# A change to a kernel

A Trainium2 kernel in raw Bass. Each change is traced through the code before it is run; then its result is given, and at the end why.

## The inputs

From the reference program:

~~~python
kernel_name = 'mk_decoder_postln_d1_seqx_r8_197fe4'
~~~

The reference program's inputs, by name, type and shape:

~~~text
x: float32 [16, 56, 256]
ctx_1024: float32 [16, 1500, 128]
L0_attn_Wq: float32 [16, 256, 16]
L0_attn_bq: float32 [16, 16]
L0_attn_Wk: float32 [16, 256, 16]
L0_attn_bk: float32 [16, 16]
L0_attn_Wv: float32 [16, 256, 16]
L0_attn_bv: float32 [16, 16]
L0_attn_Wo: float32 [256, 256]
L0_attn_bo: float32 [256]
L0_xattn_Wq: float32 [256, 2048]
L0_xattn_Wk: float32 [128, 2048]
L0_xattn_Wv: float32 [128, 2048]
L0_xattn_Wo: float32 [2048, 256]
L0_xattn_gq: float32 [128]
L0_xattn_gk: float32 [128]
L0_ffn_proj1: float32 [1024, 256]
L0_ffn_proj1_bias: float32 [1024]
L0_ffn_proj2: float32 [256, 1024]
L0_ffn_proj2_bias: float32 [256]
L0_ffn_gate_w: float32 [256, 8]
~~~

## The kernel

This version passes the check below. Parts that the changes do not touch are left out, as marked.

~~~python
import concourse.bass as bass
from concourse import mybir
from contextlib import ExitStack
F32 = mybir.dt.float32
F32R = mybir.dt.float32r
ALU = mybir.AluOpType
ACT = mybir.ActivationFunctionType
AX = mybir.AxisListType
B, T, E = 16, 56, 256
C, SK = 128, 1500
NH, HD = 16, 16
XH, XD = 16, 128
FF = 1024
P = 128
TOK = B * T
NT = TOK // P
EC = E // P
KT = 12
KP = SK // KT
UH = 8
UW = UH * T
# ... lines 22 to 24 left out
def overlay(nc, name, shape, dt=F32):
    with nc.sbuf_tensor(name, shape, dt) as t:
        return t
# ... lines 28 to 31 left out
    return dve.scalar_tensor_tensor(y, y, gain, t, ALU.mult, ALU.mult)
def linker(dve, sem):
    n = [0]
    def link(ins):
        n[0] += 1
# ... lines 37 to 43 stand in the diff
            return ctx.enter_context(nc.sbuf_tensor(name, shape, dt))
        def sem(name):
            return ctx.enter_context(nc.semaphore(name))
        PAIRS = B // 2
        NP = 4
# ... lines 49 to 53 left out
        bo = sb("sa_bo", [P, E])
        causal = sb("sa_causal", [P, T])
        parity = sb("sa_parity", [P, 2])
        qT = sb("sa_qT", [P, EC, TOK + 8])
        kT2 = sb("sa_kT2", [P, EC, 2, TOK])
# ... lines 59 to 65 stand in the diff
        rmax = sb("sa_rmax", [P, NP, NH])
        rsum = sb("sa_rsum", [P, 2, NH])
        lna = sb("sa_lna", [P, NT])
        lnl = sb("sa_lnl", [P, NT])
        lny = sb("sa_lny", [P, NT])
        lnt = sb("sa_lnt", [P, NT])
        ps = ctx.enter_context(nc.psum_tensor("sa_ps", [P, 8, 512], F32))
        scratch = qo[:, :, :].rearrange("p h t -> p (h t)")
        xwvT = scratch[:, 0:XH * C].rearrange("p (h c) -> p h c", h=XH)
        xwo = scratch[:, XH * C:XH * (C + E)].rearrange("p (h e) -> p h e", h=XH)
        vo = scratch[:, XH * (C + E):XH * (C + 2 * E)]
        xwq = scratch[:, XH * (C + 2 * E):XH * (C + 2 * E) + EC * XH * XD]
        xq_hi = wk_parts[:, :, :].rearrange("p s n -> p (s n)")
        WQ_PART = EC * XH * XD // PAIRS
        FIRST_QUARTER = (0, 4)
# ... lines 81 to 104 left out
        def _(sp):
            sp.dma_start(wq[:, :, :], a.sa_wq.rearrange("(k p) n -> p k n", p=P)).then_inc(q_loaded, 16)
            for k in range(EC):
                sp.dma_start(xT[:, k, :], a.xT[k * P:(k + 1) * P, :]).then_inc(q_loaded, 16)
# ... lines 109 to 112 left out
            sp.dma_start(x_nat[:, :, :], a.x.rearrange("(n p) e -> p n e", p=P)).then_inc(x_loaded, 16)
# ... lines 114 to 120 left out
            sp.dma_start(a.vo.rearrange("p h e -> p (h e)")[:, 0:half], vo[:, 0:half]).then_inc(vo_stored, 16)
            sp.wait_ge(vo_ready, XH // 2)
            sp.dma_start(a.vo.rearrange("p h e -> p (h e)")[:, half:], vo[:, half:]).then_inc(vo_stored, 16)
        @block.gpsimd
        def _(pool):
            pool.memset(qT[:, :, TOK:TOK + 8], 0.0).then_inc(cleared, 1)
            pool.memset(vbd[:, :, :, :], 0.0).then_inc(cleared, 1)
            pool.memset(probs[:, :, :, :], 0.0).then_inc(cleared, 1)
            def shift(p):
                pr = probs[:, p % NP, :, 0:T]
                pool.wait_ge(max_ready, p + 1)
                pool.tensor_tensor(pr, pr, rmax[:, p % NP, :].unsqueeze(2).broadcast_to([P, NH, T]),
                                   ALU.subtract).then_inc(shifted, 1)
# ... lines 134 to 141 left out
            for p in range(PAIRS):
# ... lines 143 to 148 left out
                if p >= 5:
                    for n in ((0, 1, 2), (3, 4), (5, 6))[p - 5]:
                        pool.tensor_tensor(x_nat[:, n, :], x_nat[:, n, :], bo[:, :], ALU.add).then_inc(xb_ready, 1)
        @block.scalar
        def _(act):
            act.dma_start(bias[:, :, :], a.sa_bias).then_inc(bias_loaded, 16)
            act.dma_start(parity[:, :], a.parity).then_inc(bias_loaded, 16)
            act.dma_start(causal[:, :], a.causal).then_inc(bias_loaded, 16)
            act.dma_start(ident[:, :], a.ident).then_inc(ident_loaded, 16)
            act.dma_start(gains[:, :], a.gains).then_inc(ident_loaded, 16)
# ... lines 159 to 165 left out
            def take_v(m):
# ... lines 167 to 169 left out
                act.activation(vbd[0:T, 4 * m:4 * m + 4, :, 0:HD],
                               ps[0:T, m, :].rearrange("p (b g d) -> p b g d", b=4, d=HD),
                               ACT.Copy).then_inc(v_low, 1)
            def exp(p):
                pr = probs[:, p % NP, :, 0:T]
                act.wait_ge(shifted, p + 1)
                act.activation(pr, pr, ACT.Exp).then_inc(exped, 1)
            def take_pT(p):
# ... lines 178 to 180 left out
                act.activation(pT[:, p % 2, :, :], ps[:, 0:2, :].rearrange("p k (g q) -> p (k g) q", q=P),
                               ACT.Copy).then_inc(pT_ready, 1)
# ... lines 183 to 187 left out
            def take_vo(m):
                act.wait_ge(vo_mm, m + 1)
                act.activation(vo[:, m * 2 * E:(m + 1) * 2 * E], ps[:, 6 + m % 2, :], ACT.Copy).then_inc(vo_ready, 1)
            def table(g):
# ... lines 192 to 195 left out
                act.activation(lny[:, tiles], lnl[:, tiles], ACT.Exp, scale=-0.5).then_inc(ln_est, 1)
            def x1T_high(n):
                act.wait_ge(x1T_mm, n + 1)
                act.activation(x1T_hi[:, :, n * P:(n + 1) * P],
                               ps[:, n % 4, 0:EC * P].rearrange("p (k t) -> p k t", k=EC),
                               ACT.Copy).then_inc(hi_ready, 1)
# ... lines 202 to 206 left out
            for p in range(PAIRS):
# ... lines 208 to 212 left out
                if p in FIRST_QUARTER:
                    part = slice(p * WQ_PART, (p + 1) * WQ_PART)
                    act.activation(xq_hi[:, part], xwq[:, part], ACT.Copy).then_inc(xq_hi_ready, 1)
# ... lines 216 to 231 left out
        def _(dve):
# ... lines 233 to 249 left out
            def head_rows(p):
# ... lines 251 to 263 left out
                dve.tensor_reduce(rmax[:, p % NP, :], probs[:, p % NP, :, 0:T], AX.X, ALU.max).then_inc(max_ready, 1)
# ... lines 265 to 280 left out
            def normalise(g):
# ... lines 282 to 285 left out
                for n in range(*GROUPS[g]):
                    dve.tensor_scalar(z[:, n, :], z[:, n, :], mv[:, n, 0:1], lny[:, n:n + 1],
                                      ALU.subtract, ALU.mult).then_inc(x1_ready, 1)
            def x1T_low(n):
                dve.wait_ge(hi_ready, n + 1)
                dve.tensor_tensor(x1T_lo[:, :, n * P:(n + 1) * P],
                                  ps[:, n % 4, 0:EC * P].rearrange("p (k t) -> p k t", k=EC),
                                  x1T_hi[:, :, n * P:(n + 1) * P].bitcast(F32), ALU.subtract).then_inc(lo_ready, 1)
# ... lines 294 to 298 left out
            for p in range(PAIRS):
# ... lines 300 to 303 left out
                if p >= PAIRS - 2:
                    i = p - (PAIRS - 2)
                    part = slice(FIRST_QUARTER[i] * WQ_PART, (FIRST_QUARTER[i] + 1) * WQ_PART)
# ... lines 307 to 444 left out
def query_path(nc, a, ident, gains, x1T_hi, x1T_lo, qo, wk_parts, xq_lo, wk_in, ctxT_in, wk_loaded, ctxT_loaded,
               x_nat, vo_stored):
    ctx = ExitStack()
    with ctx:
        def sb(name, shape, dt=F32):
            return ctx.enter_context(nc.sbuf_tensor(name, shape, dt))
        def sem(name):
            return ctx.enter_context(nc.semaphore(name))
# ... lines 453 to 457 left out
        WQ_PART = QH * XD
        PART_AT = {0: 1, 1: 5, 3: 2, 4: 6, 6: 3, 7: 7}
# ... lines 460 to 495 left out
        def _(sp):
# ... lines 497 to 500 left out
            sp.dma_start(a.x1.rearrange("(n p) e -> p n e", p=P), x_nat[:, :, :]).then_inc(x1_stored, 16)
            sp.dma_start(wk_in, a.xk_w).then_inc(wk_loaded, 16)
            for b in range(2):
                sp.dma_start(ctxT_in[:, b, :, :].rearrange("c t p -> c (t p)"), a.ctxT[b]
                             ).then_inc(ctxT_loaded[b], 16)
            sp.wait_ge(x1_stored, 16)
            sp.wait_ge(vo_stored, 32)
# ... lines 508 to 546 left out
        def _(pool):
            pool.memset(c15[:, :], 1.5).then_inc(c15_set, 1)
            pool.wait_ge(c15_set, 1)
            for v in range(V):
# ... lines 551 to 556 left out
                pool.tensor_tensor(rt[:, i, :], c15[:, :].broadcast_to([P, QH]), rt[:, i, :], ALU.subtract).then_inc(newton, 1)
                pool.wait_ge(newton, 3 * v + 3)
                pool.tensor_tensor(rs[:, i, :], rs[:, i, :], rt[:, i, :], ALU.mult).then_inc(rs_ready, 1)
                if v in PART_AT:
                    part = slice(PART_AT[v] * WQ_PART, (PART_AT[v] + 1) * WQ_PART)
# ... lines 562 to 565 left out
        def _(act):
            act.wait_ge(gains_ready, 1)
            for v in range(LAST):
# ... lines 569 to 573 left out
                if TURN_LAG <= v < V + TURN_LAG:
# ... lines 575 to 579 left out
                    act.activation(qhT[:, quarter % 2, :, n * P:(n + 1) * P],
                                   ps[:, 4 + w % 2, :].rearrange("p (g t) -> p g t", g=QH),
                                   ACT.Copy, scale=gqk[:, 0:1]).then_inc(qhT_ready, 1)
                if v < V:
# ... lines 584 to 586 left out
                    act.activation(rs[:, v % 2, :], lg[:, v % 2, :], ACT.Exp, scale=-0.5).then_inc(table_ready, 1)
                if v in PART_AT:
                    part = slice(PART_AT[v] * WQ_PART, (PART_AT[v] + 1) * WQ_PART)
                    act.activation(xq_hi[:, part], xwq[:, part], ACT.Copy).then_inc(wq_hi_ready, 1)
                for m in products_at(v):
                    if m == 0:
                        act.wait_ge(vo_stored, 32)
                    if m % 2 == 0:
                        act.wait_ge(qp_mm, m + 1)
                        act.activation(q_prime(m), ps[:, 6, 0:UW], ACT.Copy).then_inc(qp_taken[0], 1)
        @block.vector
        def _(dve):
            link = linker(dve, dve_chain)
            dve.tensor_tensor(gqk[:, :], gains[:, 0:1], gains[:, 1:2], ALU.mult).then_inc(gains_ready, 1)
            for v in range(LAST):
# ... lines 602 to 615 left out
                for m in products_at(v):
                    if m == 0:
                        dve.wait_ge(vo_stored, 32)
# ... lines 619 to 621 left out
class Phase:
    def __init__(self, b=None, pair=None, i=0):
        self.b, self.pair, self.i = b, pair, i
    def shift(self, n):
        return Phase(self.b + n) if self.pair is None else Phase(None, self.pair, self.i + n)
    def at(self, per_phase, const):
        if self.pair is None:
            return per_phase * self.b + const
        return self.pair * (2 * per_phase) + (per_phase * self.i + const)
    def parity(self):
        return (self.i if self.b is None else self.b) % 2
    def within(self, first, last):
        return self.b is None or first <= self.b <= last
    def tokens(self):
        start = self.at(T, 0)
        return slice(start, start + T) if self.pair is None else bass.ds(start, T)
def each_phase(eng, body, loop_end):
# ... lines 639 to 643 left out
    for b in range(loop_end, B + 1):
        body(Phase(b))
def wait(eng, s, value):
    if not isinstance(value, int) or value > 0:
        eng.wait_ge(s, value)
STEPS = 2 * KT
SHIFT_LAG = KT + 2
EXP_LAG = SHIFT_LAG + 1
# ... lines 652 to 661 stand in the diff
HALF = 0.5 * XD ** -0.5
QW = UW // QC
MAX_TURN, MAX_SPREAD = 1, 2
def pos_s(ph, j):
    h, t = divmod(j, KT)
    if ph.b is not None:
        u = 2 * ph.b + h
        return KT * u + t + (u - 2 + (t > TD) if u >= 2 else 0)
    return ph.at(2 * (KT + 1), (KT + 1) * h + t - 2 + (t > TD))
def pos_d(ph, h):
    if ph.b is not None:
        u = 2 * ph.b + h
        return min(KT * u + TD + 1, STEPS * B) + u - 2
    return ph.at(2 * (KT + 1), (KT + 1) * h + TD - 1)
def bank_s(ph, j):
    h, t = divmod(j, KT)
    return pos_s(ph, j) % 2 if ph.b is not None else (h + t + (t > TD)) % 2
def bank_d(ph, h):
    return pos_d(ph, h) % 2 if ph.b is not None else (h + TD + 1) % 2
def closes(ph, j):
    return j % KT == (TD_LAST if ph.b == B and j >= KT else TD) and (
        ph.b is None or 2 <= 2 * ph.b + j // KT <= 2 * B + 1)
def splits_den(ph, j):
    return j >= 0 and ph.b != B and j % KT == TD - 2 and closes(ph, j + 2)
def lagged(ph, j, lag):
    y = j - lag
    return y if ph.b is None or 0 <= STEPS * ph.b + y < STEPS * B else None
def ended_half(ph, h):
    return ph.b is None or 1 <= 2 * ph.b + h <= 2 * B
def lagged_pair(ph, j, lag):
    y = lagged(ph, j, lag)
    return y if y is not None and y % 2 == 0 else None
# ... lines 694 to 705 stand in the diff
    return [divmod(i, XH) for i in range(first, last)]
def vector_heads(ph):
    return UH if ph.b == -1 else WH
def split_at(ph, j):
    if j % 4 or not ph.within(-1, 14):
        return None
# ... lines 712 to 718 stand in the diff
        def sb(name, shape, dt=F32):
            return ctx.enter_context(nc.sbuf_tensor(name, shape, dt))
        def sem(name):
# ... lines 722 to 728 stand in the diff
        sq = sb("xa_sq", [KP, 2, WH * XD])
        cmax = sb("xa_cmax", [P, UW])
        den_hi = sb("xa_den_hi", [KP, UW], F32R)
        gmax = sb("xa_gmax", [KP, 2, UW])
        den2 = sb("xa_den2", [KP, 2, UW])
        den_lo = overlay(nc, "xa_den_lo", [KP, UW], F32R)
# ... lines 735 to 743 left out
        ident = sb("xa_ident", [P, P], F32R)
        ident_in = probs[:, NPR - 1, 0:P]
# ... lines 746 to 748 left out
        s_ps = ctx.enter_context(nc.psum_tensor("xa_s_ps", [P, 2, 512], F32))
        o_ps = ctx.enter_context(nc.psum_tensor("xa_o_ps", [P, 2, 512], F32))
        def score_slot(j):
            return scores[0:KP, j % STEPS, :, :].rearrange("p h q -> p (h q)")
        def score_pair(y):
# ... lines 754 to 759 stand in the diff
            if ph.b == -1:
                return scores[0:KP, KT + 4 * (j % 2):KT + 4 * (j % 2) + 3, :, :].rearrange("p s h q -> p (s h q)")[:, 0:UH * XD]
            return sq[:, j % 2, :]
        wk_hi_ready, wk_lo_ready, ones_set = (
            sem("xa_wk_hi_ready"), sem("xa_wk_lo_ready"), sem("xa_ones_set"))
        nat_loaded = [sem(f"xa_nat_loaded{i}") for i in range(2)]
        part_loaded = [[sem(f"xa_part_loaded{i}_{c}") for c in range(KT // 2)] for i in range(2)]
        hi_ready, lo_ready = sem("xa_hi_ready"), sem("xa_lo_ready")
        qhi_ready, qlo_ready = sem("xa_qhi_ready"), sem("xa_qlo_ready")
        k_done, squared, summed = sem("xa_k_done"), sem("xa_squared"), sem("xa_summed")
        mean_ready, ln_ready, table_ready, rk_ready = (
# ... lines 771 to 776 stand in the diff
        max_done, gmax_ready = sem("xa_max_done"), sem("xa_gmax_ready")
        ident_loaded, ident_ready = sem("xa_ident_loaded"), sem("xa_ident_ready")
        max_turned, qmax_ready, max_spread = sem("xa_max_turned"), sem("xa_qmax_ready"), sem("xa_max_spread")
        shift_done, exp_done, den_done, pv_done = (
            sem("xa_shift_done"), sem("xa_exp_done"), sem("xa_den_done"), sem("xa_pv_done"))
        o_taken = sem("xa_o_taken")
        block = ctx.enter_context(nc.Block())
        def nat_loads(ph):
            return 16 * (ph.b // 2 + 1) if ph.b is not None else ph.pair * 16 + 16 * (ph.i // 2 + 1)
        @block.sync
        def _(sp):
            def load_part(ph, c):
                sp.wait_ge(s_done, pos_s(ph, KT + 2 * c + 1) + 1)
                to = ph.shift(2)
                src = a.ctxT[to.b] if to.b is not None else a.ctxT[bass.ds(to.at(1, 0), 1)].rearrange("o c k -> (o c) k")
                sp.dma_start(ctxT_in[:, to.parity(), 2 * c:2 * c + 2, :].rearrange("c t p -> c (t p)"),
                             src[:, 2 * c * KP:(2 * c + 2) * KP]).then_inc(part_loaded[to.parity()][c], 16)
            def load_nat(ph):
                src = a.ctx[ph.b].rearrange("(p t) c -> p (t c)", t=KT) if ph.b is not None else \
                    a.ctx[bass.ds(ph.at(1, 0), 1)].rearrange("o (p t) c -> (o p) (t c)", t=KT)
                sp.dma_start(ctx_nat[:, ph.parity(), :, :].rearrange("p t c -> p (t c)"), src
# ... lines 798 to 810 stand in the diff
                    sp.dma_start(vo[:, :, :], a.vo).then_inc(vo_loaded, 16)
                if ph.b == B:
                    sp.wait_ge(s_done, pos_s(Phase(B - 1), STEPS - 1) + 1)
                    sp.dma_start(late.w1[:, :, :], a.w1T.rearrange("(k p) f -> p k f", p=P)).then_inc(late.w1_loaded, 16)
                    sp.dma_start(late.x1[:, :, :], a.x1.rearrange("(n p) e -> p n e", p=P)).then_inc(late.x1_loaded, 16)
                    sp.dma_start(late.ident[:, :], a.ident).then_inc(late.x1_loaded, 16)
                    sp.dma_start(late.b1[:, :], a.b1).then_inc(late.b_loaded, 16)
                    sp.dma_start(late.b2[:, :], a.b2.partition_broadcast(P)).then_inc(late.b_loaded, 16)
                    sp.wait_ge(pv_done, STEPS * (B - 1))
                    sp.dma_start(late.w2[:, :, :], a.w2T.rearrange("(k p) e -> p k e", p=P)).then_inc(late.w2_loaded, 16)
            sp.dma_start(ident_in, a.ident).then_inc(ident_loaded, 16)
            each_phase(sp, body, 12)
        @block.gpsimd
        def _(pool):
# ... lines 825 to 827 left out
            def q_low(ph, h):
                pool.wait_ge(qhi_ready, ph.at(2, h + 1))
                pool.tensor_tensor(q_lo[:, h, :, :], qo[:, UH * h:UH * h + UH, ph.tokens()],
                                   q_hi[:, h, :, :].bitcast(F32), ALU.subtract).then_inc(qlo_ready, 1)
            def split_low(ph, c):
                i = ph.parity()
                pool.wait_ge(hi_ready, ph.at(KT // 2, c + 1))
                pool.tensor_tensor(ctxT_lo[:, i, 2 * c:2 * c + 2, :], ctxT_in[:, i, 2 * c:2 * c + 2, :],
                                   ctxT_hi[:, i, 2 * c:2 * c + 2, :].bitcast(F32), ALU.subtract).then_inc(lo_ready, 1)
            def refine_rk(ph, ahead, g):
                n = 3 if ahead else 2
                rk_g = rk[:, ph.shift(ahead).parity(), g, :]
# ... lines 840 to 844 left out
                pool.tensor_tensor(nt[:, :, :], c15[:, :].unsqueeze(2).broadcast_to([KP, KT // 2, XH]), nt[:, :, :],
                                   ALU.subtract).then_inc(newton, 1)
# ... lines 847 to 849 left out
            def body(ph):
                if ph.b == -1:
                    q_low(Phase(0), 0)
                for j in range(STEPS):
                    h, t = divmod(j, KT)
                    if splits_den(ph, j - 1):
                        pool.wait_ge(den_hi_ready, ph.at(2, h - 1))
                        pool.tensor_tensor(den_lo[:, :], den[:, :], den_hi[:, :].bitcast(F32), ALU.subtract
                                           ).then_inc(den_lo_ready, 1)
                    if split_at(ph, j):
                        ahead, c = split_at(ph, j)
                        split_low(ph.shift(ahead), c)
                    for step, ahead, g in ((13, 1, slice(0, 6)), (1, 0, slice(6, 12))):
# ... lines 863 to 871 stand in the diff
                    if y is not None and y % KT:
                        wait(pool, exp_done, ph.at(STEPS, y + 2))
                        if y % KT == 2:
                            wait(pool, den_done, ph.at(2 * ADDS, ADDS * (y // KT)))
                            so_far = probs_pair(y - 2)
                        else:
                            wait(pool, den_done, ph.at(2 * ADDS, ADDS * (y // KT) + y % KT // 2 - 1))
                            so_far = den2[:, :, :]
                        pool.tensor_tensor(den2[:, :, :], probs_pair(y), so_far, ALU.add).then_inc(den_done, 1)
                    y = lagged_pair(ph, j, FOLD_LAG)
                    if y is not None and y % KT == KT - 2:
                        before = Phase(ph.b, ph.pair, ph.i) if h else ph.shift(-1)
                        if before.b is None or 2 * before.b + 1 - h >= 2:
# ... lines 885 to 890 stand in the diff
        @block.scalar
        def _(act):
            def q_high(ph, h):
                act.activation(q_hi[:, h, :, :], qo[:, UH * h:UH * h + UH, ph.tokens()], ACT.Copy
                               ).then_inc(qhi_ready, 1)
            def split_high(ph, c):
                i = ph.parity()
                if ph.within(0, 1) and ph.b is not None:
                    act.wait_ge(ctxT_loaded[i], 16)
                else:
                    act.wait_ge(part_loaded[i][c], 16 * (ph.b // 2) if ph.b is not None else
                                ph.pair * 16 + 16 * (ph.i // 2))
                if ph.within(2, B):
                    act.wait_ge(s_done, pos_s(ph.shift(-2), KT + 2 * c + 1) + 1)
                act.activation(ctxT_hi[:, i, 2 * c:2 * c + 2, :], ctxT_in[:, i, 2 * c:2 * c + 2, :],
                               ACT.Copy).then_inc(hi_ready, 1)
            def body(ph):
                for j in range(STEPS):
# ... lines 909 to 912 left out
                    if ph.within(-1, 14):
                        wait(act, k_done, ph.at(2 * STEPS, 2 * STEPS + 2 * j + 1))
                        wait(act, summed, ph.at(STEPS, STEPS + j - 1))
                        act.activation(squares(ph, j)[:, 0:4 * XD], k_ps[0:KP, (2 * j) % 3, :], ACT.Square
                                       ).then_inc(squared, 1)
                    if t == MAX_SPREAD and ended_half(ph, h):
                        act.wait_ge(max_spread, ph.at(2, h))
                        wait(act, shift_done, ph.at(STEPS, KT * (h - 2)))
                        act.activation(gmax[:, 1 - h, :], o_ps[0:KP, 1 - h, 0:UW], ACT.Copy
                                       ).then_inc(gmax_ready, 1)
                    if closes(ph, j):
                        n = ph.at(2, h - 1)
                        act.wait_ge(s_done, pos_d(ph, h) + 1)
                        wait(act, o_taken, ph.at(2, h - 2))
                        act.activation(rden[:, :], s_ps[:, bank_d(ph, h), 0:UW], ACT.Ln).then_inc(den_ln, 1)
                        act.wait_ge(den_ln, n)
                        act.activation(rden[:, :], rden[:, :], ACT.Exp, scale=-1.0).then_inc(den_table, 1)
                    y = lagged_pair(ph, j, EXP_LAG)
                    if y is not None:
                        wait(act, shift_done, ph.at(STEPS, y + 2))
                        wait(act, pv_done, ph.at(STEPS, y - NPR + 2))
# ... lines 934 to 939 stand in the diff
                        for g in range(own, 4):
                            head = UH * (j % 2) + 4 + g
                            cols = k_ps[0:KP, (2 * j + 1) % 3, g * XD:(g + 1) * XD]
                            act.activation(cols, cols, ACT.Square, accum_out=ss[:, j // 2, head:head + 1])
                        act.activation(squares(ph, j)[:, 4 * XD:(4 + own) * XD],
                                       k_ps[0:KP, (2 * j + 1) % 3, 0:own * XD], ACT.Square).then_inc(squared, 1)
                    if splits_den(ph, j):
                        act.wait_ge(den_done, ph.at(2 * ADDS, ADDS * (h - 1)))
                        act.activation(den_hi[:, :], den[:, :], ACT.Copy).then_inc(den_hi_ready, 1)
                    for step, ahead, g in ((13, 1, slice(0, 6)), (1, 0, slice(6, 12))):
                        if j == step and ph.shift(ahead).within(0, 15):
# ... lines 951 to 954 left out
                            act.activation(rk[:, ph.shift(ahead).parity(), g, :], lg[:, :, :], ACT.Exp, scale=-0.5
                                           ).then_inc(table_ready, 1)
                    if t == 4 and ph.within(0, 15) and not (ph.b == 15 and h == 1):
                        if h == 1:
                            act.wait_ge(s_done, pos_s(ph, KT - 1) + 1)
                        elif ph.b != 0:
                            act.wait_ge(s_done, pos_s(ph.shift(-1), STEPS - 1) + 1)
                        q_high(ph.shift(h), 1 - h)
            act.wait_ge(ident_loaded, 16)
            act.activation(ident[:, :], ident_in, ACT.Copy).then_inc(ident_ready, 1)
            act.wait_ge(ones_set, 2)
            act.activation(ones_r[:, :], ones[:, :], ACT.Copy).then_inc(ones_r_set, 1)
            act.wait_ge(wk_loaded, 16)
            split_high(Phase(0), 0)
            for c in range(4):
                part = slice(c * 512, (c + 1) * 512)
                act.activation(wk_hi[:, part], wk_in[:, part], ACT.Copy).then_inc(wk_hi_ready, 1)
# ... lines 972 to 974 left out
        def _(dve):
            def body(ph):
                for j in range(STEPS):
                    h, t = divmod(j, KT)
                    if ph.within(0, 15):
                        wait(dve, s_done, pos_s(ph, j) + 1)
# ... lines 981 to 984 left out
                        if t == 0:
                            wait(dve, max_done, ph.at(2 * (KT - 1), (KT - 1) * h))
                            dve.tensor_tensor(max_ps[0:KP, 0:UW].rearrange("p (g q) -> p g q", q=T), raw, key_scale,
                                              ALU.mult)
                        wait(dve, exp_done, ph.at(STEPS, j - STEPS + 1))
                        dve.tensor_tensor(scores[0:KP, j, :, :], raw, key_scale, ALU.mult).then_inc(s_taken, 1)
                    if t == MAX_TURN and ended_half(ph, h):
                        dve.wait_ge(max_turned, ph.at(2, h))
                        dve.tensor_reduce(qmax[:, :],
                                          o_ps[0:QW, 1 - h, 0:QC * KP].rearrange("p (c k) -> p c k", c=QC),
                                          AX.X, ALU.max).then_inc(qmax_ready, 1)
                    if (ph.within(-1, 14) and j >= 1) or (ph.within(0, 15) and j == 0):
                        i = (j - 1) % STEPS
                        of = ph if j >= 1 else ph.shift(-1)
                        dve.wait_ge(squared, ph.at(2 * STEPS, 2 * STEPS + 2 * j))
                        dve.tensor_reduce(ss[:, i // 2, UH * (i % 2):UH * (i % 2) + vector_heads(of)],
                                          squares(of, i).rearrange("p (g d) -> p g d", d=XD), AX.X, ALU.add
                                          ).then_inc(summed, 1)
                    if ph.within(0, 15) and t >= 1:
                        dve.wait_ge(s_taken, pos_s(ph, j) + 1)
                        wait(dve, max_done, ph.at(2 * (KT - 1), (KT - 1) * h + t - 1))
                        if t == KT - 1:
                            wait(dve, max_turned, ph.at(2, h))
                        dve.tensor_tensor(cmax[0:KP, :] if t == KT - 1 else max_ps[0:KP, 0:UW], score_slot(j),
                                          max_ps[0:KP, 0:UW], ALU.max).then_inc(max_done, 1)
                    for step, ahead, g in ((13, 1, slice(0, 6)), (1, 0, slice(6, 12))):
                        if not ph.shift(ahead).within(0, 15):
                            continue
                        n = 3 if ahead else 2
                        if j == step:
                            dve.wait_ge(summed, ph.at(STEPS, STEPS + KT if ahead else STEPS))
                            dve.scalar_tensor_tensor(ss[:, g, :], ss[:, g, :], HALF / XD,
                                                     max_ps[0:KP, UW:UW + 1].unsqueeze(2)
# ... lines 1018 to 1028 stand in the diff
                        dve.wait_ge(den_table, ph.at(2, h - 1))
                        dve.tensor_tensor(rd, rd, rden[:, :], ALU.mult).then_inc(den_step, 1)
                        dve.wait_ge(den_step, ph.at(2, h - 1))
                        dve.scalar_tensor_tensor(rden[:, :], rd, 2.0, rden[:, :], ALU.subtract, ALU.mult
                                                 ).then_inc(s_taken, 1)
                        dve.wait_ge(s_taken, pos_d(ph, h) + 1)
                        dve.wait_ge(pv_done, ph.at(STEPS, KT * (h - 1)))
                        dve.scalar_tensor_tensor(qo[:, UH * h:UH * h + UH, ph.shift(-1).tokens()],
                                                 o_ps[:, h, 0:UW].rearrange("p (g q) -> p g q", q=T), -1.0,
# ... lines 1038 to 1043 left out
            dve.wait_ge(wk_loaded, 16)
            for c in range(4):
                part = slice(c * 512, (c + 1) * 512)
                dve.wait_ge(wk_hi_ready, c + 1)
                dve.tensor_tensor(wk_lo[:, part], wk_in[:, part], wk_hi[:, part].bitcast(F32), ALU.subtract
                                  ).then_inc(wk_lo_ready, 1)
# ... lines 1050 to 1059 stand in the diff
                i, t, cols = ph.shift(1).parity(), j // 2, slice((2 * (j % 2) + c) * 512, (2 * (j % 2) + c + 1) * 512)
                return three(k_ps[0:KP, (2 * j + c) % 3, :], ctxT_hi[:, i, t, :], ctxT_lo[:, i, t, :],
                             wk_hi[:, cols], wk_lo[:, cols])
            def turn_max(ph, h):
                wait(pe, max_done, ph.at(2 * (KT - 1), (KT - 1) * h))
                wait(pe, o_taken, ph.at(2, h - 2))
                for c in range(QC):
                    mm = pe.transpose(o_ps[0:QW, 1 - h, c * KP:(c + 1) * KP],
                                      cmax[0:KP, c * QW:(c + 1) * QW], ident[0:KP, 0:KP].bitcast(F32))
                mm.then_inc(max_turned, 1)
            def spread_max(ph, h):
                pe.wait_ge(qmax_ready, ph.at(2, h))
                for c in range(QC):
                    mm = pe.matmul(o_ps[0:KP, 1 - h, c * QW:(c + 1) * QW],
                                   qmax[:, c:c + 1].broadcast_to([QW, KP]), ident[0:QW, 0:QW],
                                   start=True, stop=True)
                mm.then_inc(max_spread, 1)
            def body(ph):
                for j in range(STEPS):
                    h, t = divmod(j, KT)
                    if ph.within(-1, 14):
# ... lines 1081 to 1083 left out
                        wait(pe, squared, ph.at(2 * STEPS, 2 * STEPS + 2 * j - 2))
                        project_k(ph, j, 0).then_inc(k_done, 1)
                    if ph.within(0, 15):
# ... lines 1087 to 1089 left out
                        wait(pe, s_taken, pos_s(ph, j) - 1)
                        i = ph.parity()
                        three(s_ps[0:KP, bank_s(ph, j), 0:UW], ctxT_hi[:, i, t, :], ctxT_lo[:, i, t, :],
                              q_hi[:, h, :, :].rearrange("p g q -> p (g q)"),
                              q_lo[:, h, :, :].rearrange("p g q -> p (g q)")).then_inc(s_done, 1)
                    if closes(ph, j):
                        out = s_ps[:, bank_d(ph, h), 0:UW]
                        wait(pe, s_taken, pos_d(ph, h) - 1)
                        if ph.b == B:
                            pe.wait_ge(den_done, ph.at(2 * ADDS, ADDS * (h - 1)))
                            pe.matmul(out, ones[:, 0:1].broadcast_to([KP, P]), den[:, :],
                                      start=True, stop=True).then_inc(s_done, 1)
                        else:
                            pe.wait_ge(den_hi_ready, ph.at(2, h - 1))
                            pe.matmul(out, ones_r[:, 0:1].broadcast_to([KP, P]), den_hi[:, :], start=True, stop=False)
                            pe.wait_ge(den_lo_ready, ph.at(2, h - 1))
                            pe.matmul(out, ones_r[:, 0:1].broadcast_to([KP, P]), den_lo[:, :],
# ... lines 1107 to 1110 left out
                        spread_max(ph, h)
                    if ph.within(-1, 14):
                        wait(pe, squared, ph.at(2 * STEPS, 2 * STEPS + 2 * j - 1))
                        project_k(ph, j, 1).then_inc(k_done, 1)
                    y = lagged(ph, j, PV_LAG)
# ... lines 1116 to 1127 stand in the diff
                            pe.wait_ge(squared, 2 * STEPS * B)
                        pe.matmul(early_ps[:, n // 2, (n % 2) * E:(n % 2 + 1) * E], qo[:, head, n * P:(n + 1) * P], vo[:, head, :],
                                  start=(head == 0), stop=(head == XH - 1))
            pe.wait_ge(ones_set, 2)
            pe.wait_ge(ident_ready, 1)
            pe.wait_ge(ones_r_set, 1)
            each_phase(pe, body, 14)
def output_and_mlp(nc, a, qo, hT_hi, hT_lo, vo, late, early_ps):
    ctx = ExitStack()
    with ctx:
        def sb(name, shape, dt=F32):
            return ctx.enter_context(nc.sbuf_tensor(name, shape, dt))
        def sem(name):
            return ctx.enter_context(nc.semaphore(name))
        FC = FF // P
        NHB = 4
        w1, w2, b1, b2, ident, x1 = late.w1, late.w2, late.b1, late.b2, late.ident, late.x1
# ... lines 1145 to 1149 left out
        x2T_hi = sb("om_x2T_hi", [P, EC, TOK], F32R)
        x2T_lo = sb("om_x2T_lo", [P, EC, TOK], F32R)
# ... lines 1152 to 1181 left out
        def _(pool):
            for i, (w, hi, lo) in enumerate(((w1, w1_hi, w1_lo), (w2, w2_hi, w2_lo))):
                pool.wait_ge(w_hi_ready, i + 1)
                pool.tensor_tensor(lo[:, :, :], w[:, :, :], hi[:, :, :].bitcast(F32), ALU.subtract).then_inc(w_lo_ready, 1)
# ... lines 1186 to 1190 left out
        def _(act):
            def table(i, g, count):
# ... lines 1193 to 1196 left out
                act.activation(lny[:, i, tiles], lnl[:, i, tiles], ACT.Exp, scale=-0.5).then_inc(ln_y, 1)
            def x2T_high(n):
                act.wait_ge(x2T_mm, n + 1)
                act.activation(x2T_hi[:, :, n * P:(n + 1) * P],
                               ps[:, turn_bank(n), 0:EC * P].rearrange("p (k t) -> p k t", k=EC),
                               ACT.Copy).then_inc(x2T_hi_ready, 1)
            act.wait_ge(late.w1_loaded, 16)
            act.activation(w1_hi[:, :, :], w1[:, :, :], ACT.Copy).then_inc(w_hi_ready, 1)
            table(0, 0, 1)
            act.wait_ge(late.w2_loaded, 16)
            act.activation(w2_hi[:, :, :], w2[:, :, :], ACT.Copy).then_inc(w_hi_ready, 1)
# ... lines 1208 to 1232 left out
        def _(dve):
# ... lines 1234 to 1242 left out
            def normalise(i, g, count):
# ... lines 1244 to 1247 left out
                for n in range(*GROUPS[i][g]):
                    dve.tensor_scalar(z[:, n, :], z[:, n, :], mv[:, n, 0:1], lny[:, i, n:n + 1],
                                      ALU.subtract, ALU.mult).then_inc(out_ready if i else x2_ready, 1)
            def x2T_low(n):
                dve.wait_ge(x2T_hi_ready, n + 1)
                dve.tensor_tensor(x2T_lo[:, :, n * P:(n + 1) * P],
                                  ps[:, turn_bank(n), 0:EC * P].rearrange("p (k t) -> p k t", k=EC),
                                  x2T_hi[:, :, n * P:(n + 1) * P].bitcast(F32), ALU.subtract).then_inc(x2T_lo_ready, 1)
# ... lines 1256 to 1267 left out
            for m in range(2 * FC):
# ... lines 1269 to 1277 left out
                dve.tensor_tensor(hT_lo[:, f, n * UW:(n + 1) * UW], h_in[:, m % NHB, :],
                                  hT_hi[:, f, n * UW:(n + 1) * UW].bitcast(F32), ALU.subtract).then_inc(h_lo_ready, 1)
# ... lines 1280 to 1288 left out
        def _(pe):
            def three(out, l_hi, l_lo, r_hi, r_lo, first, last):
                pe.matmul(out, l_hi, r_hi, start=first, stop=False)
                pe.matmul(out, l_hi, r_lo, start=False, stop=False)
                return pe.matmul(out, l_lo, r_hi, start=False, stop=last)
# ... lines 1294 to 1328 left out
            for n in range(NT):
# ... lines 1330 to 1333 left out
                for f in range(FC):
                    mm = three(ps[:, (6, 7, 0, 1)[n % 4], 0:E], hT_hi[:, f, rows], hT_lo[:, f, rows],
# ... lines 1336 to 1339 left out
def overlay_after(nc, space, name, shape):
    with nc.sbuf_tensor(name + "_space", [P, space // 4], F32):
        return overlay(nc, name, shape)
def late_tensors(nc, ctx):
    late = Arrays()
    ctxT_in_at = 4 * (XH * TOK + 2 * XH * XD)
    parts_at = ctxT_in_at + 4 * (2 * KT * KP + NPR * UW) + 64
    late.w1 = overlay_after(nc, ctxT_in_at, "late_w1", [P, EC, FF])
    late.x1 = overlay_after(nc, parts_at, "late_x1", [P, NT, E])
    late.ident = overlay_after(nc, parts_at + 4 * NT * E, "late_ident", [P, P])
# ... lines 1350 to 1353 left out
    late.w1_loaded = ctx.enter_context(nc.semaphore("late_w1_loaded"))
    late.w2_loaded = ctx.enter_context(nc.semaphore("late_w2_loaded"))
    late.x1_loaded = ctx.enter_context(nc.semaphore("late_x1_loaded"))
    late.b_loaded = ctx.enter_context(nc.semaphore("late_b_loaded"))
    return late
def program(nc, a):
    with nc.psum_tensor("early_ps", [P, EARLY // 2, 512], F32) as early_ps:
        pass
    with ExitStack() as outer:
        vo_loaded = outer.enter_context(nc.semaphore("vo_loaded"))
        late = late_tensors(nc, outer)
        with ExitStack() as ctx:
# ... lines 1366 to 1373 stand in the diff
            ctxT_loaded = [ctx.enter_context(nc.semaphore(f"ctxT_loaded{i}")) for i in range(2)]
            vo_stored = ctx.enter_context(nc.semaphore("vo_stored"))
            xT = overlay(nc, "xT", [P, EC, TOK])
            with nc.sbuf_tensor("x1T_lo", [P, EC, TOK], F32R) as x1T_lo, \
                    nc.sbuf_tensor("x1T_hi", [P, EC, TOK], F32R) as x1T_hi, \
# ... lines 1379 to 1388 stand in the diff
        outer.enter_context(nc.sbuf_tensor("late_space", [P, (late.end - 4 * XH * TOK) // 4], F32))
        output_and_mlp(nc, a, qo, hT_hi, hT_lo, vo, late, early_ps)
def kernel(**inputs):
    import numpy as np
# ... lines 1393 to 1401 left out
    x = g["x"].reshape(TOK, E)
    ctx = g["ctx_1024"]
    host = {
        "x": x,
        "xT": x.T,
        "ctx": ctx,
        "ctxT": ctx.reshape(B, KP, KT, C).transpose(0, 3, 2, 1).reshape(B, C, SK),
# ... lines 1409 to 1414 left out
        "gains": np.stack([g["L0_xattn_gq"], g["L0_xattn_gk"]], axis=1),
        "w1T": g["L0_ffn_proj1"].T, "b1": columns(g["L0_ffn_proj1_bias"]),
        "w2T": g["L0_ffn_proj2"].T, "b2": g["L0_ffn_proj2_bias"],
        "ident": np.eye(P, dtype=np.float32),
# ... lines 1419 to 1428 left out
    a.x1 = nc.dram_tensor("x1_scratch", (TOK, E), F32, kind="Internal").ap()
    a.vo = nc.dram_tensor("vo_scratch", (P, XH, E), F32, kind="Internal").ap()
# ... lines 1431 to 1433 left out
~~~

## The check

Each version is built for the chip and then run in the instruction-level simulator with its race detector on. The run must end, and the outputs must be finite and agree with the reference within bounds. A version can fail by a data race, a semaphore race, a deadlock, NaN or inf, wrong values, a read of memory that it has not written, or a refusal by the build. The simulator fills memory that was never written with NaN and refuses most reads of bytes that still belong to an earlier tile.

## Change 1, to the kernel above

~~~diff
--- before.py
+++ after.py
@@ -37,7 +37,7 @@
         ins.then_inc(sem, 1)
         dve.wait_ge(sem, n[0])
     return link
-def self_attention(nc, a, ident, gains, x_nat, xT, x1T_hi, x1T_lo, qo, wk_parts, xq_lo, vo_stored):
+def self_attention(nc, a, ident, gains, x_nat, xT, yT, x1T_hi, x1T_lo, qo, wk_parts, xq_lo, vo_stored):
     ctx = ExitStack()
     with ctx:
         def sb(name, shape, dt=F32):
@@ -59,7 +59,6 @@
         vbd = sb("sa_vbd", [P, B, NH // 2, 2 * HD])
         probs = sb("sa_probs", [P, NP, NH, 64])
         pT = sb("sa_pT", [P, 2, NH // 2, P])
-        yT = sb("sa_yT", [P, EC, TOK])
         z = x_nat
         stat = sb("sa_stat", [P, NT, 6])
         mv = sb("sa_mv", [P, NT, 2])
@@ -652,10 +651,12 @@
 DEN_LAG = EXP_LAG + 2
 FOLD_LAG = DEN_LAG + 1
 ADDS = KT // 2
-PV_LAG = EXP_LAG + 3
+PV_LAG = EXP_LAG + 5
+LOW_LAG = EXP_LAG + 3
+NAT_SPLITS = (8, 12)
 TD = 8
-TD_LAST = 6
-NPR = 6
+TD_LAST = 8
+NPR = 8
 EARLY = 6
 WH = 6
 QC = 4
@@ -694,12 +695,16 @@
 def adds_done(ph, y):
     half, k = y // KT, y % KT // 2
     return ph.at(2 * ADDS, ADDS * half + max(k, 1))
-def vector_shifts(ph):
-    return ph.b == B
+def vector_shifts(y):
+    return y % KT < KT // 2
+SPLIT_PAIRS = KT // 2 - 1
+def pairs_split(ph, y):
+    return ph.at(2 * SPLIT_PAIRS, SPLIT_PAIRS * (y // KT) + y % KT // 2)
+ODD_PARTS = ((1, 3), (3, 6))
 def early_products(ph, j):
     if ph.b == B - 1 and j >= 4:
         first, last = 3 * (j - 4), 3 * (j - 3)
-    elif ph.b == B and j < KT + TD_LAST:
+    elif ph.b == B and j < STEPS - TD + 2:
         first, last = 3 * (STEPS - 4) + 2 * j, 3 * (STEPS - 4) + 2 * (j + 1)
     else:
         return []
@@ -712,7 +717,7 @@
     if j == 20:
         return (2, 0) if ph.within(-1, 13) else None
     return (1, j // 4 + 1)
-def cross_attention(nc, a, qo, wk_parts, ctxT_in, ctxT_lo, probs, wk_in, wk_loaded, ctxT_loaded, vo, vo_loaded,
+def cross_attention(nc, a, qo, wk_parts, ctxT_in, ctxT_lo, probs, probs_r, wk_in, wk_loaded, ctxT_loaded, vo, vo_loaded,
                     late, early_ps):
     ctx = ExitStack()
     with ctx:
@@ -722,7 +727,10 @@
             return ctx.enter_context(nc.semaphore(name))
         wk_hi, wk_lo = wk_parts[:, 0, :], wk_parts[:, 1, :]
         ctxT_hi = sb("xa_ctxT_hi", [P, 2, KT, KP], F32R)
+        nat_r = overlay(nc, "xa_nat_r", [KP, 2, KT, C], F32R)
         ctx_nat = sb("xa_ctx_nat", [KP, 2, KT, C])
+        nat_hi = sb("xa_nat_hi", [KP, 2, SPLIT_PAIRS, C], F32R)
+        p_hi = sb("xa_p_hi", [KP, NPR // 2, UW], F32R)
         q_hi = sb("xa_q_hi", [P, 2, UH, T], F32R)
         q_lo = sb("xa_q_lo", [P, 2, UH, T], F32R)
         scores = sb("xa_scores", [P, STEPS, UH, T])
@@ -754,6 +762,14 @@
             return scores[0:KP, y % STEPS:y % STEPS + 2, :, :].rearrange("p s h q -> p s (h q)")
         def gmax_pair(y):
             return gmax[:, (y // KT) % 2, :].unsqueeze(1).broadcast_to([KP, 2, UW])
+        def spread_pair(y):
+            return o_ps[0:KP, (y // KT) % 2, 0:UW].unsqueeze(1).broadcast_to([KP, 2, UW])
+        def odd_tiles(nat, ph, part):
+            first, last = ODD_PARTS[part]
+            return nat[:, ph.parity(), :, :].rearrange("p (t o) c -> p t o c", o=2)[:, first:last, 1, :]
+        def odd_hi(ph, part):
+            first, last = ODD_PARTS[part]
+            return nat_hi[:, ph.parity(), first - 1:last - 1, :]
         def probs_pair(y):
             return probs[0:KP, y % NPR:y % NPR + 2, :]
         def squares(ph, j):
@@ -771,6 +787,8 @@
             sem("xa_mean_ready"), sem("xa_ln_ready"), sem("xa_table_ready"), sem("xa_rk_ready"))
         den_ln, den_table, den_step = (
             sem("xa_den_ln"), sem("xa_den_table"), sem("xa_den_step"))
+        nat_hi_ready, nat_lo_ready, p_hi_ready, p_lo_ready = (
+            sem("xa_nat_hi_ready"), sem("xa_nat_lo_ready"), sem("xa_p_hi_ready"), sem("xa_p_lo_ready"))
         newton, eps_set = sem("xa_newton"), sem("xa_eps_set")
         den_hi_ready, den_lo_ready, ones_r_set = sem("xa_den_hi_ready"), sem("xa_den_lo_ready"), sem("xa_ones_r_set")
         s_done, s_taken = sem("xa_s_done"), sem("xa_s_taken")
@@ -798,13 +816,13 @@
                              ).then_inc(nat_loaded[ph.parity()], 16)
             def body(ph):
                 if ph.within(0, 13):
-                    load_part(ph, 0)
-                    load_part(ph, 1)
+                    for c in range(4):
+                        load_part(ph, c)
                 if ph.within(-1, 14):
                     wait(sp, pv_done, ph.at(STEPS, 0))
                     load_nat(ph.shift(1))
                 if ph.within(0, 13):
-                    for c in range(2, KT // 2):
+                    for c in range(4, KT // 2):
                         load_part(ph, c)
                 if ph.b == B - 1:
                     sp.wait_ge(k_done, 2 * STEPS * B)
@@ -863,9 +881,10 @@
                         if j == step + 1 and ph.shift(ahead).within(0, 15):
                             refine_rk(ph, ahead, g)
                     y = lagged_pair(ph, j, SHIFT_LAG)
-                    if y is not None and not vector_shifts(ph):
-                        if y % KT == 0:
+                    if y is not None and not vector_shifts(y):
+                        if y % KT == KT // 2:
                             pool.wait_ge(gmax_ready, ph.at(2, y // KT + 1))
+                        pool.wait_ge(shift_done, ph.at(STEPS, y))
                         pool.tensor_tensor(score_pair(y), score_pair(y), gmax_pair(y), ALU.subtract
                                            ).then_inc(shift_done, 2)
                     y = lagged_pair(ph, j, DEN_LAG)
@@ -885,6 +904,18 @@
                             wait(pool, s_done, pos_d(before, 1 - h) + 1)
                         wait(pool, den_done, ph.at(2 * ADDS, ADDS * (y // KT + 1) - 1))
                         pool.tensor_tensor(den[:, :], den2[:, 0, :], den2[:, 1, :], ALU.add).then_inc(den_done, 1)
+                    y = lagged_pair(ph, j, LOW_LAG)
+                    if y is not None and y % KT:
+                        pool.wait_ge(p_hi_ready, pairs_split(ph, y))
+                        pool.wait_ge(den_done, adds_done(ph, y))
+                        pool.tensor_tensor(probs_r[0:KP, (y + 1) % NPR, :], probs[0:KP, (y + 1) % NPR, :],
+                                           p_hi[:, y // 2 % (NPR // 2), :].bitcast(F32), ALU.subtract
+                                           ).then_inc(p_lo_ready, 1)
+                    if j - 1 in NAT_SPLITS and ph.within(0, 15):
+                        part = NAT_SPLITS.index(j - 1)
+                        pool.wait_ge(nat_hi_ready, ph.at(2, part + 1))
+                        pool.tensor_tensor(odd_tiles(nat_r, ph, part), odd_tiles(ctx_nat, ph, part),
+                                           odd_hi(ph, part).bitcast(F32), ALU.subtract).then_inc(nat_lo_ready, 1)
                     if t == 6 and ph.within(0, 15) and not (ph.b == 15 and h == 1):
                         q_low(ph.shift(h), 1 - h)
             each_phase(pool, body, 14)
@@ -934,6 +965,13 @@
                         if ph.b is None or STEPS * ph.b + y >= NPR:
                             wait(act, den_done, adds_done(ph, y - NPR))
                         act.activation(probs_pair(y), score_pair(y), ACT.Exp).then_inc(exp_done, 2)
+                        if y % KT:
+                            act.activation(p_hi[:, y // 2 % (NPR // 2), :], score_slot(y + 1), ACT.Exp
+                                           ).then_inc(p_hi_ready, 1)
+                    if j in NAT_SPLITS and ph.within(0, 15):
+                        part = NAT_SPLITS.index(j)
+                        act.wait_ge(nat_loaded[ph.parity()], nat_loads(ph))
+                        act.activation(odd_hi(ph, part), odd_tiles(ctx_nat, ph, part), ACT.Copy).then_inc(nat_hi_ready, 1)
                     if ph.within(-1, 14):
                         own = vector_heads(ph) - 4
                         act.wait_ge(k_done, ph.at(2 * STEPS, 2 * STEPS + 2 * j + 2))
@@ -1018,11 +1056,11 @@
                                                      .broadcast_to([KP, KT // 2, XH]), ALU.mult, ALU.add
                                                      ).then_inc(mean_ready, 1)
                     y = lagged_pair(ph, j, SHIFT_LAG)
-                    if y is not None and vector_shifts(ph):
+                    if y is not None and vector_shifts(y):
                         if y % KT == 0:
-                            dve.wait_ge(gmax_ready, ph.at(2, y // KT + 1))
-                        dve.wait_ge(shift_done, ph.at(STEPS, y))
-                        dve.tensor_tensor(score_pair(y), score_pair(y), gmax_pair(y), ALU.subtract
+                            dve.wait_ge(max_spread, ph.at(2, y // KT + 1))
+                        wait(dve, shift_done, ph.at(STEPS, y))
+                        dve.tensor_tensor(score_pair(y), score_pair(y), spread_pair(y), ALU.subtract
                                           ).then_inc(shift_done, 2)
                     if closes(ph, j):
                         rd = s_ps[:, bank_d(ph, h), 0:UW]
@@ -1050,10 +1088,10 @@
             each_phase(dve, body, 14)
         @block.tensor
         def _(pe):
-            def three(out, l_hi, l_lo, r_hi, r_lo):
-                pe.matmul(out, l_hi, r_hi, start=True, stop=False)
+            def three(out, l_hi, l_lo, r_hi, r_lo, first=True, last=True):
+                pe.matmul(out, l_hi, r_hi, start=first, stop=False)
                 pe.matmul(out, l_hi, r_lo, start=False, stop=False)
-                return pe.matmul(out, l_lo, r_hi, start=False, stop=True)
+                return pe.matmul(out, l_lo, r_hi, start=False, stop=last)
             def project_k(ph, j, c):
                 if ph.b == -1 and j < 2:
                     pe.wait_ge(wk_lo_ready, 2 * j + c + 1)
@@ -1116,12 +1154,21 @@
                     if y is not None:
                         ty, hy, of = y % KT, (y // KT) % 2, ph.shift(y // STEPS)
                         if ty == 0:
+                            pe.wait_ge(shift_done, ph.at(STEPS, y + KT // 2))
+                            pe.wait_ge(gmax_ready, ph.at(2, y // KT + 1))
                             wait(pe, o_taken, ph.at(2, y // KT - 1))
                             if hy == 0:
                                 pe.wait_ge(nat_loaded[of.parity()], nat_loads(of))
-                        wait(pe, exp_done, ph.at(STEPS, y + 1))
-                        pe.matmul(o_ps[:, hy, 0:UW], ctx_nat[:, of.parity(), ty, :], probs[0:KP, y % NPR, :],
-                                  start=(ty == 0), stop=(ty == KT - 1)).then_inc(pv_done, 1)
+                                pe.wait_ge(nat_lo_ready, of.at(2, 2))
+                        if ty % 2 and ty > 1:
+                            pe.wait_ge(p_lo_ready, pairs_split(ph, y - 1))
+                            three(o_ps[:, hy, 0:UW], nat_hi[:, of.parity(), ty // 2 - 1, :],
+                                  nat_r[:, of.parity(), ty, :], p_hi[:, (y - 1) // 2 % (NPR // 2), :],
+                                  probs_r[0:KP, y % NPR, :], False, ty == KT - 1).then_inc(pv_done, 1)
+                        else:
+                            wait(pe, exp_done, ph.at(STEPS, y + 1))
+                            pe.matmul(o_ps[:, hy, 0:UW], ctx_nat[:, of.parity(), ty, :], probs[0:KP, y % NPR, :],
+                                      start=(ty == 0), stop=False).then_inc(pv_done, 1)
                     for n, head in early_products(ph, j):
                         if n == 0 and head == 0:
                             pe.wait_ge(vo_loaded, 16)
@@ -1366,8 +1413,10 @@
             qo = ctx.enter_context(nc.sbuf_tensor("qo", [P, XH, TOK], F32))
             vo = overlay(nc, "vo", [P, XH, E])
             wk_parts = ctx.enter_context(nc.sbuf_tensor("wk_parts", [P, 2, XH * XD], F32R))
+            yT = overlay(nc, "sa_yT", [P, EC, TOK])
             ctxT_lo = overlay(nc, "ctxT_lo", [P, 2, KT, KP], F32R)
             ctxT_in = ctx.enter_context(nc.sbuf_tensor("ctxT_in", [P, 2, KT, KP], F32))
+            probs_r = overlay(nc, "probs_r", [P, NPR, UW], F32R)
             probs = ctx.enter_context(nc.sbuf_tensor("probs", [P, NPR, UW], F32))
             wk_in = probs[:, :, :].rearrange("p n q -> p (n q)")[:, 0:XH * XD]
             wk_loaded = ctx.enter_context(nc.semaphore("wk_loaded"))
@@ -1379,10 +1428,10 @@
                     nc.sbuf_tensor("xq_lo", [P, EC * XH * XD], F32R) as xq_lo, \
                     nc.sbuf_tensor("x_nat", [P, NT, E], F32) as x_nat, \
                     nc.sbuf_tensor("ident", [P, P], F32) as ident, nc.sbuf_tensor("gains", [P, 2], F32) as gains:
-                self_attention(nc, a, ident, gains, x_nat, xT, x1T_hi, x1T_lo, qo, wk_parts, xq_lo, vo_stored)
+                self_attention(nc, a, ident, gains, x_nat, xT, yT, x1T_hi, x1T_lo, qo, wk_parts, xq_lo, vo_stored)
                 query_path(nc, a, ident, gains, x1T_hi, x1T_lo, qo, wk_parts, xq_lo, wk_in, ctxT_in, wk_loaded,
                            ctxT_loaded, x_nat, vo_stored)
-            cross_attention(nc, a, qo, wk_parts, ctxT_in, ctxT_lo, probs, wk_in, wk_loaded, ctxT_loaded, vo, vo_loaded,
+            cross_attention(nc, a, qo, wk_parts, ctxT_in, ctxT_lo, probs, probs_r, wk_in, wk_loaded, ctxT_loaded, vo, vo_loaded,
                             late, early_ps)
         hT_hi = outer.enter_context(nc.sbuf_tensor("hT_hi", [P, FF // P, TOK], F32R))
         hT_lo = outer.enter_context(nc.sbuf_tensor("hT_lo", [P, FF // P, TOK], F32R))
~~~

### Trace

1. Hunks in order.
- `self_attention` takes `yT` as an argument; `sb("sa_yT")` goes.
- Constants: `PV_LAG` 18→20, `LOW_LAG` 18, `NAT_SPLITS` (8, 12), `TD_LAST` 8, `NPR` 8. `SHIFT_LAG` 14, `EXP_LAG` 15, `DEN_LAG` 17 and `FOLD_LAG` 18 stay.
- `vector_shifts(y)`: DVE takes pairs 0, 2, 4 of each half, Pool takes 6, 8, 10. New `pairs_split`, `ODD_PARTS`. The `early_products` bound becomes `j < 18`.
- New SBUF: `nat_r` over `ctx_nat`, `nat_hi`, `p_hi`; helpers `spread_pair` (reads `o_ps`), `odd_tiles`, `odd_hi`; four semaphores.
- SP: four `load_part` before `load_nat`.
- Pool: shift with a `shift_done` wait; low part of `probs` into `probs_r`; low part of the odd `ctx_nat` tiles.
- ACT: second Exp into `p_hi`; Copy into `nat_hi`.
- DVE: shift from `o_ps` after `max_spread`.
- PE: `three` gains flags; new waits at `ty == 0`; odd tiles 3 to 11 use `three`.
- `program`: overlays `yT` and `probs_r`.

2. Overlays. `yT` (7168 bytes per partition), `ctxT_lo` and `ctxT_in` (12000 bytes) start at one address. The `ctxT_in` loads stand in `query_path`, a later function than `self_attention`. The lines 497 to 500 ahead of them and the uses of `yT` are left out. `probs_r` and `nat_r` match the tensors under them in size. The SBUF total cannot be formed. Growth is 3584 + 5120 + 7168 bytes less the 7168 of `yT`, so 8704.

3. Early products. Phase 15 gives indices 0 to 59. Phase 16 with `j < 18` gives 60 to 95, which is `EARLY * XH` = 96. The old bound was 12 + 6 = 18, the same count.

4. End of phase 16. `lagged` needs 384 + y < 384, so y < 0. The last PV is y = -1, at j = 19. `closes` fires at j = 20 with `TD_LAST` 8, and DVE's `pv_done` wait there is 384 + 12·0 = 384, met at j = 19. In a middle phase the half closed at j = 8 has y = -24 to -13, with the last PV at j = 7. PE's `o_taken` wait for y = -12 comes at j = 8, after PE's own denominator matmul in the same step, so DVE can close.

5. Shift chain. DVE at y = 0 (j = 14) waits on `max_spread` 2b+1, which is the spread of phase b at j = 14 into `o_ps[0:KP, 1 - h]`, bank 0. `spread_pair(0)` reads bank 0, as intended. Every shift waits for `shift_done` ≥ 24b + y, so the increments of the two engines form one chain. For Python's y = -10, `y % KT` is 2 and `(y // KT) % 2` is 1, the correct half. Pool's first pair of a half, `y % KT == 6`, waits on `gmax_ready`.

6. Is bank 0 overwritten while DVE reads it? The PV matmul with `start=True` for y = 0 comes at j = 20, behind `pe.wait_ge(shift_done, ph.at(STEPS, y + KT // 2))`, value 24b + 6. That covers pairs 0, 2 and 4. `gmax_ready` covers ACT's copy. Both readers finish first.

7. Two engines in one bank. At t = 2, ACT waits on `max_spread` ≥ `ph.at(2, h)` and runs `act.activation(gmax[:, 1 - h, :], o_ps[0:KP, 1 - h, 0:UW], ACT.Copy)`. With b = 0, j = 14, h = 1, that is value 1 and bank 0, partitions 0 to 124. Its other wait, `wait(act, shift_done, ph.at(STEPS, KT * (h - 2)))`, is -12 and is skipped.
DVE at j = 14 waits on `max_spread` ≥ 1 as well and reads `o_ps[0:KP, 0, 0:UW]`. It reads it again at j = 16 and 18. The hunk replaced DVE's `gmax_ready` wait with `max_spread`.

8. Does another wait order the two reads? At j = 14, ahead of the shift, DVE waits on `exp_done` j - 23 (skipped at b = 0) and on `squared` 48 + 2·14 = 76. ACT posts two `squared` per step from phase -1, so 76 is its second Square of j = 13. That instruction precedes the `gmax` copy of j = 14 in ACT's stream. The `s_done` wait is for PE's score matmul of j = 14, and PE's `squared` wait at that point is 74. None of these follows the copy. In the other direction, ACT's first wait on a fresh shift is `shift_done` ≥ 2 at j = 15, after the copy. So one increment releases both engines onto bank 0 with nothing between them.
The reads at j = 16 and 18 wait on `squared` ≥ 80, which is after the copy, so they are ordered. The Trainium skill, page "PSUM — Partial Sum Buffer", states that two different engines on one bank and quadrant at once raise `PSUM_COLLISION`, a ScalarE read against a VectorE read included. The pair recurs at j = 2 on bank 1 and in every phase.

9. `p_hi` and `probs_r`. Slots are `y // 2 % 4`, and 24 is a multiple of `NPR`, so the slots run on across phases. ACT rewrites a slot after `pv_done` ≥ y - 6, which covers the matmuls of y - 8 and y - 7. Those waited on `p_lo_ready`, so Pool's read and write are done. `pairs_split` for y = 2 gives 1, for y = 10 gives 5, for y = 14 gives 6 and for y = -2 gives -5 + 5 = 0 above 10b; these agree with the increments.
Pool overwrites odd slot y+1 after `den_done` ≥ `adds_done(ph, y)`; for y = 2 that is add 1, which reads pairs 2 and 0. Tile 1 stays whole for the plain matmul.

10. The second Exp reads `score_slot(y + 1)` after `exp_done` has been posted by the first Exp. DVE rewrites that slot at step y+1 of the next phase behind `exp_done` only. At step y of that phase DVE waited on `squared` of ACT's step y - 1, which lies after ACT's step y + 15 - 24 = y - 9. For y = 8 the Exp is at j = 23 and the rewrite at the next j = 9, with ACT's later Squares in between. The PSUM page gives ScalarE's queue as strict FIFO. The cover is indirect but present.

11. `nat_hi` and `nat_r`. ACT at j = 8 and 12 waits on `nat_loaded`. That load waited on `pv_done` ≥ 24(b - 1), so phase b - 2's matmuls have left `nat_hi` of this parity. PE's wait `of.at(2, 2)` at j = 20 is met by Pool at j = 13. Odd tiles 3, 5 and 7, 9, 11 map to `nat_hi` 0 to 4, and `ty // 2 - 1` gives 0 for tile 3 and 4 for tile 11.
Can the load stall ACT? `load_nat` for b+1 now follows `load_part` c = 3 (`s_done` of j = 19) and `pv_done` ≥ 24b, reached at j = 19 of phase b. It is issued well ahead of j = 8. `nat_r` tiles are written under that name by Pool before PE reads them.

12. Accumulation. Tile 0 starts the group and tile 11 stops it through `three`. No other write enters bank `hy` between j = 20 and the next j = 7, since `turn_max` for that bank comes at the next j = 13.

13. Weighing. Counts, slots and waits close, and the space total is open. The unordered ACT and DVE reads of `o_ps` bank 0 at phase 0, j = 14 exist in every run and come first among the printed faults. The forecast is a PSUM bank conflict, with the doubt that both accesses are reads.

Verdict before the run: it fails with a data race (chance of passing: 42 in 100).

### Result

The version failed with a data race.

~~~text
PsumBankConflict: PSUM bank conflict (core 0): DVE READ(xa_o_ps) and the earlier Activation READ(xa_o_ps) both use PSUM bank 6, partitions 0-31, and nothing orders them: the earlier instruction is Activation instruction #333 and engine DVE is only synchronized with Activation instructions through #329.
Prior Instruction I-3658 : ACT Activation wait:S[xa_max_spread]>=1 out=[dt.float32@xa_gmax_set:[[896, 125], [1, 448]]] in=[dt.float32@xa_o_ps_set:[[1024, 125], [1, 448]], 0, 1, 0] func=ActivationFunctionType.Copy  update:S[xa_gmax_ready]++1
Current Instruction I-5648 : DVE TensorTensor out=[dt.float32@xa_scores_set:[[10752, 125], [1, 896]]] in=[dt.float32@xa_scores_set:[[10752, 125], [1, 896]], dt.float32@xa_o_ps_set:[[1024, 125], [0, 2], [1, 448]]] op=AluOpType.subtract  update:S[xa_shift_done]+=2
~~~

## Trying a fix

Steps 7 and 8 found this fault: Activation #333 is the `gmax` copy, the DVE TensorTensor is the first shift, and bank 6 holds `o_ps` bank 0. DVE must wait for `gmax_ready`; ACT waiting for the shift would delay Pool's pairs. One line serves both halves.

~~~diff
--- before.py
+++ after.py
@@ -1059,5 +1059,5 @@
                     if y is not None and vector_shifts(y):
                         if y % KT == 0:
-                            dve.wait_ge(max_spread, ph.at(2, y // KT + 1))
+                            dve.wait_ge(gmax_ready, ph.at(2, y // KT + 1))
                         wait(dve, shift_done, ph.at(STEPS, y))
                         dve.tensor_tensor(score_pair(y), score_pair(y), spread_pair(y), ALU.subtract
~~~

The copy waits for `max_spread` and posts `gmax_ready`, so DVE's shift follows both the spread and the copy. For y = 0 the value is 2b + 1, posted at ACT's j = 14. That ACT step asks DVE only for `summed` of step 13 and older shifts, so no cycle closes. The new wait also orders `scores` rewrites behind the second Exp in phase 15. Faults in later phases that this early stop hid remain the main doubt. Chance of passing: 77 in 100.

The patched version passed the check.

The run confirms that the patched line closes the fault and that the rest of the change passes with it; it was not run on a chip. It is a cure: DVE's first shift of a half gives up its overlap with the copy.

In the try, "would delay Pool's pairs" is not shown: Pool's first pair waits for `shift_done` ≥ 24b + 6 anyway. "asks DVE only" guesses at left-out lines 909 to 912.

## Why change 1 failed

The rule comes from the Trainium skill, "PSUM — Partial Sum Buffer": two engines may not use one bank and quadrant at once, two reads included. In the passing kernel DVE's shift read `gmax` in SBUF after `gmax_ready`, so it never met the copy in this bank. A run on a chip goes wrong when the reads overlap: the page reports status 1004 and mostly wrong values for colliding readers.

The trace in hindsight. The forecast before the change's run was right; steps 7 and 8 decided it. The results settle step 13's doubts: two reads conflict, and the build found space.

False steps:
- 2, "so 8704": `yT` was freed in `self_attention` only; `cross_attention` has 15872 bytes more to hold.
- 8, "in every phase": phase -1 has no pair, phase 0 only j = 14, phase 16 only j = 2.
- 9, "Those waited on `p_lo_ready`": the even matmul y - 8 waits on `exp_done`.
- 10, "behind `exp_done` only": the rewrite's step also waits on `s_done`.
- 10, "At step y of that phase DVE waited on `squared`": in phase 15 it does so only at j = 0; there `s_done`, posted after PE's `p_lo_ready` wait, covers the rewrite.

Steps 2, 5 and 12 rested on left-out lines (`yT` uses, the condition of the `spread_max` call, and the `turn_max` call). Step 8's list of waits also passed over left-out lines (981 to 984, 1081 to 1083, 1087 to 1089); the message, which has DVE synchronized only through Activation #329, bears it out.

To carry over. When a change points an engine's access at a PSUM bank and quadrant that another engine also uses, check that waits order the two accesses against each other, even when both are reads. Two readers that both wait on the producing matmul's semaphore are not ordered by it.
